# A change to a kernel

A Trainium2 kernel in raw Bass. Each change is traced through the code before it is run; then its result is given, and at the end why.

## The inputs

From the reference program:

~~~python
kernel_name = 'mk_seq_postln_d1_jaxref_r8_cdbf9e'
_drawn_inputs = setup_inputs
def setup_inputs(seed: int=0):
    np.random.seed(seed)
    _w = jnp.asarray
    def _L0_attn_setup():
        import jax, jax.numpy as jnp
        import numpy as np
        N_HEADS = 16
        HEAD_DIM = 64
        DIM = 128
        BATCH = 2
        SEQ = 256
        key = jax.random.key(seed)
        ks = jax.random.split(key, 6)
        hd = N_HEADS * HEAD_DIM
        scale_in = 1.0 / np.sqrt(DIM)
        scale_out = 1.0 / np.sqrt(hd)
        return {'x': jax.random.normal(ks[0], (BATCH, SEQ, DIM), dtype=jnp.float32), 'Wq': jax.random.normal(ks[1], (DIM, hd), dtype=jnp.float32) * scale_in, 'Wk': jax.random.normal(ks[2], (DIM, hd), dtype=jnp.float32) * scale_in, 'Wv': jax.random.normal(ks[3], (DIM, hd), dtype=jnp.float32) * scale_in, 'Wo': jax.random.normal(ks[4], (hd, DIM), dtype=jnp.float32) * scale_out, 'bo': jnp.zeros((DIM,), dtype=jnp.float32)}
    _L0_attn_in = _L0_attn_setup()
    def _L0_ffn_setup():
        import jax, jax.numpy as jnp
        import numpy as np
        TOP_K = 2
        key = jax.random.key(seed)
        k1, k2, k3, k4 = jax.random.split(key, 4)
        B, S, H, F, E = (2, 256, 128, 352, 8)
        hidden_states = jax.random.normal(k1, (B, S, H), dtype=jnp.float32)
        wqkv = jax.random.normal(k2, (3 * E, H), dtype=jnp.float32) * 0.02
        w1 = jax.random.normal(k3, (E, 2 * F, H), dtype=jnp.float32) * 0.02
        w2 = jax.random.normal(k4, (E, H, F), dtype=jnp.float32) * 0.02
        return {'hidden_states': hidden_states, 'wqkv': wqkv, 'w1': w1, 'w2': w2}
    _L0_ffn_in = _L0_ffn_setup()
    _d = {'L0_attn_x': _L0_attn_in['x'], 'L0_attn_Wq': _L0_attn_in['Wq'], 'L0_attn_Wk': _L0_attn_in['Wk'], 'L0_attn_Wv': _L0_attn_in['Wv'], 'L0_attn_Wo': _L0_attn_in['Wo'], 'L0_attn_bo': _L0_attn_in['bo'], 'L0_ffn_wqkv': _L0_ffn_in['wqkv'], 'L0_ffn_w1': _L0_ffn_in['w1'], 'L0_ffn_w2': _L0_ffn_in['w2']}
    _x0 = _d['L0_attn_x']
    _d['L0_attn_x'] = jax.random.normal(jax.random.fold_in(jax.random.key(seed), 1), (2, 1024, 128), dtype=_x0.dtype)
    del _x0
    return _d
def setup_inputs(seed=0):
    import zlib
    import numpy as np
    out = dict(_drawn_inputs(seed))
    spreads = {'L0_attn_bo': (0.0, 0.1)}
    factors = {'L0_ffn_wqkv': 8.0, 'L0_ffn_w1': 8.0, 'L0_ffn_w2': 8.0}
    for name, (base, spread) in spreads.items():
        noise = np.random.default_rng([zlib.crc32(name.encode()), seed]).standard_normal(out[name].shape)
        drawn = base * np.exp(spread * noise) if base else spread * noise
        out[name] = jnp.asarray(drawn.astype(out[name].dtype))
    for name, factor in factors.items():
        out[name] = (out[name] * factor).astype(out[name].dtype)
    return out
~~~

## The kernel

This version passes the check below. Parts that the changes do not touch are left out, as marked.

~~~python
from contextlib import ExitStack
import concourse.bass as bass
from concourse import mybir
ALU = mybir.AluOpType
ACT = mybir.ActivationFunctionType
AX = mybir.AxisListType
F32 = mybir.dt.float32
F32R = mybir.dt.float32r
F16 = mybir.dt.float16
P = 128
B, S, D = 2, 1024, 128
H, HD = 16, 64
E, F = 8, 352
T = B * S // P
TB = S // P
PAIRS = B * H // 2
VW = 2 * HD + 1
EPS = 1e-5
SCALE = HD ** -0.5
EXP_BIAS = 4.0
V_TOP = 32768.0
POOL_COLS = 832
CH = 8
PCH = 2 * CH
LEAD_S = 3
LEAD_M = 14
PRO_MISC = 9
MISC = 10
F_CHUNKS = [(0, 128), (128, 128), (256, 96)]
def load_and_values(nc, io, mem):
    with ExitStack() as ctx:
        sb = lambda name, shape, dt: ctx.enter_context(nc.sbuf_tensor(name, shape, dt))
        sem = lambda name: ctx.enter_context(nc.semaphore(name))
# ... lines 34 to 40 left out
        vps = ctx.enter_context(nc.psum_tensor("vps", [P, 2, 2, 512], F32))
# ... lines 42 to 47 left out
        block = ctx.enter_context(nc.Block())
        @block.sync
        def _(sp):
            sp.dma_start(xT[:], io["xT"]).then_inc(s_xT, 16)
            sp.dma_start(wv[:], io["Wv"]).then_inc(s_wv, 16)
            sp.dma_start(mem["y"][:], io["x"].rearrange("b (t p) d -> p (b t) d", p=P)).then_inc(s_x, 16)
            sp.dma_start(bo[:], io["bo"].rearrange("(a d) -> a d", a=1).broadcast_to([P, D])).then_inc(s_bo, 16)
            for t in range(T):
                sp.wait_ge(s_vhi, 2 * t + 2)
                sp.wait_ge(s_vlo, 2 * t + 2)
                b, i = divmod(t, TB)
                dst = io["v_dram"][b * H // 2:(b + 1) * H // 2, :, i, :].rearrange("j p c -> p j c")
                sp.dma_start(dst, vt[:, t % 2].rearrange("p (j a) c -> p j (a c)", a=2)).then_inc(s_vout[t % 2], 16)
            for k in range(2):
                sp.wait_ge(s_vout[k], 16 * T // 2)
        @block.gpsimd
        def _(pool):
            nc.gpsimd.memset(mem["ident"][:], 0.0).then_inc(s_zero, 1)
            pool.wait_ge(s_zero, 1)
            nc.gpsimd.affine_select(out=mem["ident"][:], in_=mem["ident"][:], compare_op=ALU.not_equal, fill=1.0,
                                    base=0, pattern=[[-1, P]], channel_multiplier=1).then_inc(s_ident, 1)
            pool.wait_ge(s_top, 2)
            nc.gpsimd.partition_all_reduce(alltops[:], tops[:], P, bass.bass_isa.ReduceOp.max).then_inc(s_alltop, 1)
            pool.wait_ge(s_ident, 1)
# ... lines 72 to 99 left out
        def _(act):
            act.wait_ge(s_bound, 3)
            act.wait_ge(s_ones, 1)
            for t in range(T):
                if t >= 2:
                    act.wait_ge(s_vout[t % 2], 16 * (t // 2))
                for h in range(2):
                    act.wait_ge(s_vps, 2 * t + h + 1)
                    part = vt[:, t % 2, h * H // 2:(h + 1) * H // 2, :]
                    nc.scalar.activation(part[:, :, 0:HD], vps[:, t % 2, h, :].rearrange("p (h c) -> p h c", c=HD),
                                         ACT.Copy, scale=mem["vscale"][:, 0:1]).then_inc(s_vhi, 1)
        @block.tensor
        def _(pe):
            pe.wait_ge(s_xT, 16)
            pe.wait_ge(s_wv, 16)
            for t in range(T):
                for h in range(2):
                    if t >= 2:
                        pe.wait_ge(s_vlo, 2 * (t - 2) + h + 1)
                    nc.tensor.matmul(vps[:, t % 2, h, :], xT[:, t * P:(t + 1) * P], wv[:, h * 512:(h + 1) * 512],
                                     start=True, stop=True).then_inc(s_vps, 1)
def attention(nc, io, mem):
    with ExitStack() as ctx:
        sb = lambda name, shape, dt: ctx.enter_context(nc.sbuf_tensor(name, shape, dt))
        sem = lambda name: ctx.enter_context(nc.semaphore(name))
# ... lines 125 to 140 left out
        sps = ctx.enter_context(nc.psum_tensor("sps", [P, 2, 1024], F32))
        mps = ctx.enter_context(nc.psum_tensor("mps", [P, 1024], F32))
        ops = ctx.enter_context(nc.psum_tensor("ops", [P, 512], F32))
        misc = ctx.enter_context(nc.psum_tensor("misc", [P, 512], F32))
        O = ops[:, 0:4 * (HD + 1)].rearrange("p (q c) -> p q c", c=HD + 1)
# ... lines 146 to 148 left out
        s_exp, s_hi = sem("s_exp"), sem("s_hi")
        s_mx, s_subv, s_used, s_oevac = sem("s_mx"), sem("s_subv"), sem("s_used"), sem("s_oevac")
        s_rec, s_init, s_subp = sem("s_rec"), sem("s_init"), sem("s_subp")
        block = ctx.enter_context(nc.Block())
# ... lines 153 to 217 left out
        def _(pe):
# ... lines 219 to 250 left out
            def turn_maxima(a, job, items):
                pe.wait_ge(s_mx, items)
                pe.wait_ge(s_used, job)
                nc.tensor.transpose(misc[0:TB, 0:P], mx[:, a, :], mem["ident"][:]).then_inc(s_misc, 1)
            def turn_output(par, half, job, units):
                pe.wait_ge(s_oevac, units)
                pe.wait_ge(s_used, job)
                for q in range(4):
                    mm = nc.tensor.transpose(misc[:, q * P:(q + 1) * P], mem["ao"][:, par, 4 * half + q, :],
                                             mem["ident"][:])
                mm.then_inc(s_misc, 1)
            def project_output(par, job, loads):
                pe.wait_ge(s_wo, loads)
                pe.wait_ge(s_used, job)
                for q in range(4):
                    mm = nc.tensor.matmul(misc[:, q * P:(q + 1) * P], aoT[:, q, :], mem["wo"][:, par, :],
                                          start=True, stop=True)
                mm.then_inc(s_misc, 1)
            def values(par, a, c, n, pair):
                half, kk = divmod(c, CH // 2)
# ... lines 271 to 277 left out
                for kt in range(2):
                    v = vbuf[:, par, 2 * kk + kt, a, :]
                    for q in range(4):
# ... lines 281 to 285 left out
                        mm = nc.tensor.matmul(O[:, q, :], pl[:, buf, w], v[:, 0:HD + 1], start=False,
                                              stop=(kk == CH // 2 - 1 and kt == 1 and q == 3), skip_group_check=True)
                mm.then_inc(s_pv, 1)
            for pair in range(2):
                for k in range(4):
# ... lines 291 to 332 left out
        @block.scalar
        def _(act):
            def exps(c, n):
                act.wait_ge(s_scores, n + 1)
                buf = q = n if c is None else c
                nc.scalar.activation(p32[:, q % 4, :], sps[:, buf % 2, :], ACT.Exp, bias=EXP_BIAS, scale=SCALE)
                nc.scalar.activation(ph[:, q % 4, :], sps[:, buf % 2, :], ACT.Exp, bias=EXP_BIAS, scale=SCALE).then_inc(s_exp, 1)
            def send_max(par, a, jobs, sent):
                act.wait_ge(s_used, jobs)
                if sent is not None:
                    act.wait_ge(s_negm, sent)
                act.dma_start(q_lm[HD:HD + 1, par, a, :].bitcast(F32),
                              negm[:, a, :].bitcast(F32)).then_inc(s_negm, 16)
            def round_piece(k, job, spread):
                if spread is not None and k == 0:
                    for a in range(2):
                        act.wait_ge(s_head[a], spread)
                act.wait_ge(s_misc, job + 1)
                nc.scalar.copy(hi[:, k // 2, k % 2 * 512:(k % 2 + 1) * 512], misc[:]).then_inc(s_hi, 1)
            for pair in range(2):
                for k in range(4):
# ... lines 354 to 358 left out
            with act.Fori(0, PAIRS // 2) as it:
                for par in range(2):
                    pp = it * 2 + par
                    for s in range(PCH):
# ... lines 363 to 368 left out
                        if s == 10:
                            send_max(1 - par, 0, PRO_MISC + MISC * pp + MISC, 32 * pp + 32)
            act.wait_ge(s_negm, 16 * (2 * PAIRS + 1))
        @block.gpsimd
        def _(pool):
            def low_parts(c, n):
                pool.wait_ge(s_exp, n + 1)
                nc.gpsimd.tensor_tensor(pl[:, c % 4, 0:POOL_COLS], p32[:, c % 4, 0:POOL_COLS],
                                        ph[:, c % 4, 0:POOL_COLS], ALU.subtract).then_inc(s_subp, 1)
            low_parts(0, 0)
            low_parts(1, 1)
            low_parts(2, 2)
            with pool.Fori(0, PAIRS * PCH // 4) as it:
                for s in range(4):
                    low_parts(s + LEAD_S, it * 4 + s + LEAD_S)
        @block.vector
        def _(dve):
            def reduce_max(slot, qt, item):
                dve.wait_ge(s_maxmm, item + 1)
                nc.vector.tensor_reduce(mx[:, slot, qt:qt + 1], mps[:], AX.X, ALU.max).then_inc(s_mx, 1)
            def low_parts(c, n):
                dve.wait_ge(s_exp, n + 1)
                nc.vector.tensor_tensor(pl[:, c % 4, POOL_COLS:], p32[:, c % 4, POOL_COLS:],
                                        ph[:, c % 4, POOL_COLS:], ALU.subtract).then_inc(s_subv, 1)
            def rest_of_piece(k, job, pieces):
                dve.wait_ge(s_hi, pieces)
                cols = slice(k % 2 * 512, (k % 2 + 1) * 512)
                nc.vector.tensor_tensor(lo[:, k // 2, cols], misc[:], hi[:, k // 2, cols],
                                        ALU.subtract).then_inc(s_used, 1)
            def negate_maxima(a, job, sent):
                if sent is not None:
                    dve.wait_ge(s_negm, sent)
                dve.wait_ge(s_misc, job + 1)
                nc.vector.tensor_scalar(negm[:, a, :], misc[0:TB, 0:P], -1.0, None, ALU.mult).then_inc(s_used, 1)
            def take_turned(job):
                dve.wait_ge(s_misc, job + 1)
                nc.vector.tensor_scalar(aoT[:].rearrange("p q t -> p (q t)"), misc[:], mem["vinv"][:, 0:1], None,
                                        ALU.mult).then_inc(s_used, 1)
            def add_output(batch, half, job):
                dve.wait_ge(s_misc, job + 1)
                y = mem["y"][:, bass.ds(batch * TB + 4 * half, 4), :]
                nc.vector.tensor_tensor(y, misc[:].rearrange("p (q d) -> p q d", q=4), y, ALU.add).then_inc(s_used, 1)
            def normalise(par, a, half, unit):
                dve.wait_ge(s_pv, 4 * unit + 4)
                nc.vector.reciprocal(rec[:], O[:, :, HD]).then_inc(s_rec, 1)
                dve.wait_ge(s_rec, unit + 1)
                nc.vector.tensor_tensor(mem["ao"][:, par, 4 * half:4 * half + 4, a * HD:(a + 1) * HD], O[:, :, 0:HD],
                                        rec[:].unsqueeze(2).broadcast_to([P, 4, HD]),
                                        ALU.mult).then_inc(s_oevac, 1)
            nc.vector.memset(k_h1[HD:HD + 1].bitcast(F32), 1.0).then_inc(s_init, 1)
            nc.vector.memset(mem["ao"][:, 1], 0.0).then_inc(s_oevac, 1)
# ... lines 420 to 455 left out
def norm_and_gates(nc, io, mem):
    with ExitStack() as ctx:
        sb = lambda name, shape, dt: ctx.enter_context(nc.sbuf_tensor(name, shape, dt))
        sem = lambda name: ctx.enter_context(nc.semaphore(name))
        sq = sb("sq", [P, T, D], F32)
        st = sb("st", [P, 6, T], F32)
        wg = sb("wg", [P, 3 * E], F32)
        mixed = sb("mixed", [P, T, 3 * E], F32)
        prod = sb("prod", [P, T, E, E], F32)
        pv = sb("pv", [P, T, E, E], F32)
        g = sb("g", [P, 12, T, E], F32)
        one = sb("one", [P, 8, T], F32)
        rank = sb("rank", [P, E], F32)
        tps = ctx.enter_context(nc.psum_tensor("tps", [P, 2, 512], F32))
        gps = ctx.enter_context(nc.psum_tensor("gps", [P, 512], F32))
        s_wg, s_chain, s_sq, s_root = sem("s_wg"), sem("s_chain"), sem("s_sq"), sem("s_root")
        s_x1, s_turn, s_copied, s_mixed = sem("s_x1"), sem("s_turn"), sem("s_copied"), sem("s_mixed")
        s_shift, s_exp = sem("s_shift"), sem("s_exp")
        block = ctx.enter_context(nc.Block())
        @block.sync
        def _(sp):
            sp.dma_start(wg[:], io["wqkvT"]).then_inc(s_wg, 16)
            sp.wait_ge(s_wg, 16)
        @block.tensor
        def _(pe):
            pe.wait_ge(s_x1, 1)
            for t in range(T):
                if t >= 8 and t % 4 == 0:
                    pe.wait_ge(s_copied, t // 4 - 1)
                tr = nc.tensor.transpose(tps[:, t // 4 % 2, t % 4 * P:(t % 4 + 1) * P], mem["y"][:, t, :],
                                         mem["ident"][:])
                if t % 4 == 3:
                    tr.then_inc(s_turn, 1)
            pe.wait_ge(s_wg, 16)
            for t in range(T):
                if t % 4 == 0:
                    pe.wait_ge(s_copied, t // 4 + 1)
                mm = nc.tensor.matmul(gps[:, t * 3 * E:(t + 1) * 3 * E], mem["x1T"][:, t * P:(t + 1) * P], wg[:],
                                      start=True, stop=True)
            mm.then_inc(s_mixed, 1)
        @block.scalar
        def _(act):
            layer_norm_act(nc, act, mem["y"], sq, st, s_chain, s_sq, s_root)
            for k in range(T // 4):
                act.wait_ge(s_turn, k + 1)
                nc.scalar.copy(mem["x1T"][:, k * 512:(k + 1) * 512], tps[:, k % 2, :]).then_inc(s_copied, 1)
            act.wait_ge(s_shift, 1)
            nc.scalar.activation(prod[:], prod[:], ACT.Exp).then_inc(s_exp, 1)
            act.wait_ge(s_shift, 2)
            nc.scalar.activation(one[:, 2, :], one[:, 1, :], ACT.Exp).then_inc(s_exp, 1)
        @block.vector
        def _(dve):
            steps = [0]
            def then(ins):
                steps[0] += 1
                ins.then_inc(s_chain, 1)
                dve.wait_ge(s_chain, steps[0])
            layer_norm_dve(nc, dve, then, mem["y"], mem["y"], sq, st, s_sq, s_root, s_x1)
            for e in range(E):
                last = nc.vector.memset(rank[:, e:e + 1], float(E - e))
            then(last)
            dve.wait_ge(s_mixed, 1)
            then(nc.vector.tensor_copy(mixed[:].rearrange("p t c -> p (t c)"), gps[:, 0:T * 3 * E]))
            q, k, v = (mixed[:, :, i * E:(i + 1) * E] for i in range(3))
            full = [P, T, E, E]
            rows = lambda x: x.unsqueeze(3).broadcast_to(full)
            cols = lambda x: x.unsqueeze(2).broadcast_to(full)
            then(nc.vector.tensor_tensor(prod[:], rows(q), cols(k), ALU.mult))
            then(nc.vector.tensor_reduce(g[:, 0], prod[:], AX.X, ALU.max))
            nc.vector.tensor_tensor(prod[:], prod[:], rows(g[:, 0]), ALU.subtract).then_inc(s_shift, 1)
            dve.wait_ge(s_exp, 1)
            then(nc.vector.tensor_reduce(g[:, 1], prod[:], AX.X, ALU.add))
            then(nc.vector.tensor_tensor(pv[:], prod[:], cols(v), ALU.mult))
            then(nc.vector.tensor_reduce(g[:, 2], pv[:], AX.X, ALU.add))
            then(nc.vector.reciprocal(g[:, 3], g[:, 1]))
            then(nc.vector.tensor_tensor(g[:, 4], g[:, 2], g[:, 3], ALU.mult))
            each = lambda x: x.unsqueeze(2).broadcast_to([P, T, E])
            ranks = rank[:].unsqueeze(1).broadcast_to([P, T, E])
            def largest(logits, top, first, hot, scratch):
                then(nc.vector.tensor_reduce(top, logits, AX.X, ALU.max))
                then(nc.vector.tensor_tensor(scratch, logits, each(top), ALU.is_equal))
                then(nc.vector.tensor_tensor(scratch, scratch, ranks, ALU.mult))
                then(nc.vector.tensor_reduce(first, scratch, AX.X, ALU.max))
                then(nc.vector.tensor_tensor(hot, ranks, each(first), ALU.is_equal))
            largest(g[:, 4], one[:, 4, :], one[:, 5, :], g[:, 5], g[:, 6])
            then(nc.vector.scalar_tensor_tensor(out=g[:, 7], in0=g[:, 5], scalar=-3e38, in1=g[:, 4],
                                                op0=ALU.mult, op1=ALU.add))
            largest(g[:, 7], one[:, 6, :], one[:, 7, :], g[:, 8], g[:, 6])
            nc.vector.tensor_tensor(one[:, 1, :], one[:, 6, :], one[:, 4, :], ALU.subtract).then_inc(s_shift, 1)
            dve.wait_ge(s_exp, 2)
            then(nc.vector.tensor_scalar(one[:, 3, :], one[:, 2, :], 1.0, None, ALU.add))
            then(nc.vector.reciprocal(one[:, 0, :], one[:, 3, :]))
            then(nc.vector.tensor_tensor(one[:, 5, :], one[:, 2, :], one[:, 0, :], ALU.mult))
            then(nc.vector.tensor_tensor(g[:, 9], g[:, 5], each(one[:, 0, :]), ALU.mult))
            then(nc.vector.tensor_tensor(g[:, 10], g[:, 8], each(one[:, 5, :]), ALU.mult))
            then(nc.vector.tensor_tensor(mem["gate"][:], g[:, 9], g[:, 10], ALU.add))
def layer_norm_act(nc, act, src, sq, st, s_chain, s_sq, s_root):
    act.wait_ge(s_chain, 3)
    nc.scalar.activation(sq[:], src[:], ACT.Square).then_inc(s_sq, 1)
    act.wait_ge(s_chain, 5)
    nc.scalar.activation(st[:, 4, :], st[:, 3, :], ACT.Sqrt).then_inc(s_root, 1)
def layer_norm_dve(nc, dve, then, src, dst, sq, st, s_sq, s_root, s_done):
    full = [P, T, D]
    each = lambda x: x.unsqueeze(2).broadcast_to(full)
    then(nc.vector.tensor_reduce(st[:, 0, :], src[:], AX.X, ALU.add))
    then(nc.vector.tensor_scalar(st[:, 1, :], st[:, 0, :], 1.0 / D, None, ALU.mult))
    then(nc.vector.tensor_tensor(src[:], src[:], each(st[:, 1, :]), ALU.subtract))
    dve.wait_ge(s_sq, 1)
    then(nc.vector.tensor_reduce(st[:, 2, :], sq[:], AX.X, ALU.add))
    then(nc.vector.tensor_scalar(st[:, 3, :], st[:, 2, :], 1.0 / D, EPS, ALU.mult, ALU.add))
    dve.wait_ge(s_root, 1)
    then(nc.vector.reciprocal(st[:, 5, :], st[:, 4, :]))
    nc.vector.tensor_tensor(dst[:], src[:], each(st[:, 5, :]), ALU.mult).then_inc(s_done, 1)
def experts(nc, io, mem):
    BL = T // 4
    NC = len(F_CHUNKS)
    UNITS = BL * 2
    with ExitStack() as ctx:
        sb = lambda name, shape, dt: ctx.enter_context(nc.sbuf_tensor(name, shape, dt))
        sem = lambda name: ctx.enter_context(nc.semaphore(name))
        w1 = sb("w1", [P, 2, 2 * F], F32)
        w1_hi = sb("w1_hi", [P, 2, 2 * F], F32R)
        w1_lo = sb("w1_lo", [P, 2, 2 * F], F32R)
        x_hi = sb("x_hi", [P, T * P], F32R)
        x_lo = sb("x_lo", [P, T * P], F32R)
# ... lines 581 to 583 left out
        part = sb("part", [P, 4, D], F32)
        aps = ctx.enter_context(nc.psum_tensor("aps", [P, 3, 512], F32))
        gps = ctx.enter_context(nc.psum_tensor("gps2", [P, 3, 512], F32))
        yps = ctx.enter_context(nc.psum_tensor("yps", [P, 2, 512], F32))
        s_w = [sem("s_we0"), sem("s_we1")]
        s_xhi, s_xlo, s_whi, s_wlo = sem("s_xhi"), sem("s_xlo"), sem("s_whi"), sem("s_wlo")
        s_h, s_silu, s_he, s_y, s_part, s_add = (sem(n) for n in ("s_h", "s_silu", "s_he", "s_y", "s_part", "s_add"))
        block = ctx.enter_context(nc.Block())
        @block.sync
        def _(sp):
            def ready(x):
                return sp.snap(sp.to_reg(x))
            def load(e, par):
                sp.dma_start(w1[:, par, :], io["w1T"][bass.ds(e, 1), :, :].rearrange("o h f -> h (o f)"))\
                    .then_inc(s_w[par], 16)
                sp.dma_start(w2[:, par, 0:2, :], io["w2T"][bass.ds(e, 1), 0:2 * P, :].rearrange(
                    "o (c p) h -> p (o c) h", p=P)).then_inc(s_w[par], 16)
                sp.dma_start(w2[0:F - 2 * P, par, 2, :], io["w2T"][bass.ds(e, 1), 2 * P:F, :].rearrange(
                    "o p h -> (o p) h")).then_inc(s_w[par], 16)
            load(0, 0)
            load(1, 1)
            with sp.Fori(0, E // 2) as it:
                for par in range(2):
                    expert = ready((it * 2 + par + 2) % E)
                    used = ready(it * UNITS + (par + 1) * BL)
                    loaded = ready(it * 48 + 48)
                    sp.wait_ge(s_y, used)
                    sp.wait_ge(s_w[par], loaded)
                    load(expert, par)
            for par in range(2):
                sp.wait_ge(s_w[par], 48 * (E // 2 + 1))
        @block.tensor
        def _(pe):
            def hidden(it, k):
                over, t = divmod(k, UNITS * NC)
                u, c = divmod(t, NC)
                par, bl = divmod(u, BL)
                if bl == 0 and c == 0:
                    pe.wait_ge(s_wlo, (it + over) * 2 + par + 1)
                    pe.wait_ge(s_w[par], (it + over) * 48 + 48)
                off, n = F_CHUNKS[c]
                x = slice(bl * 512, (bl + 1) * 512)
                for out, o in ((aps, off), (gps, F + off)):
                    w = slice(o, o + n)
                    nc.tensor.matmul(out[0:n, t % 3, :], w1_hi[:, par, w], x_hi[:, x], start=True, stop=False)
                    nc.tensor.matmul(out[0:n, t % 3, :], w1_hi[:, par, w], x_lo[:, x], start=False, stop=False)
                    mm = nc.tensor.matmul(out[0:n, t % 3, :], w1_lo[:, par, w], x_hi[:, x], start=False, stop=True)
                mm.then_inc(s_h, 1)
            def down(it, k):
                u, c = divmod(k, NC)
# ... lines 634 to 639 left out
                if c == NC - 1:
                    mm.then_inc(s_y, 1)
            pe.wait_ge(s_xlo, BL)
            hidden(0, 0)
            hidden(0, 1)
            with pe.Fori(0, E // 2) as it:
# ... lines 646 to 649 left out
        def _(act):
            def round_w1(par, n):
                act.wait_ge(s_w[par], n)
                nc.scalar.copy(w1_hi[:, par, :], w1[:, par, :]).then_inc(s_whi, 1)
            for bl in range(BL):
                cols = slice(bl * 512, (bl + 1) * 512)
                nc.scalar.copy(x_hi[:, cols], mem["x1T"][:, cols]).then_inc(s_xhi, 1)
                if bl == 0:
                    round_w1(0, 48)
            def silus(it, k):
                t = k % (UNITS * NC)
                n = F_CHUNKS[t % NC][1]
                act.wait_ge(s_h, it * (UNITS * NC) + k + 1)
                nc.scalar.activation(silu[0:n, t % 3, :], aps[0:n, t % 3, :], ACT.Silu).then_inc(s_silu, 1)
            silus(0, 0)
            silus(0, 1)
            with act.Fori(0, E // 2) as it:
                for k in range(UNITS * NC):
                    silus(it, k + 2)
                    if k == BL // 2 * NC:
                        round_w1(1, it * 48 + 48)
                    if k == (BL + BL // 2) * NC:
                        round_w1(0, it * 48 + 96)
        @block.gpsimd
        def _(pool):
            def rest_of_w1(par, n):
                pool.wait_ge(s_whi, n)
                nc.gpsimd.tensor_tensor(w1_lo[:, par, :], w1[:, par, :], w1_hi[:, par, :],
                                        ALU.subtract).then_inc(s_wlo, 1)
            rest_of_w1(0, 1)
            with pool.Fori(0, E // 2) as it:
                rest_of_w1(1, it * 2 + 2)
                rest_of_w1(0, it * 2 + 3)
        @block.vector
        def _(dve):
            def gated(it, k):
                t = k % (UNITS * NC)
                n = F_CHUNKS[t % NC][1]
                dve.wait_ge(s_silu, it * (UNITS * NC) + k + 1)
                nc.vector.tensor_tensor(he[0:n, t % 3, :], silu[0:n, t % 3, :], gps[0:n, t % 3, :],
                                        ALU.mult).then_inc(s_he, 1)
            def add_unit(it, u):
                par, bl = divmod(u, BL)
                unit = it * UNITS + u
                dve.wait_ge(s_y, unit + 1)
                gate = mem["gate"][:, bl * 4:(bl + 1) * 4, bass.ds(it * 2 + par, 1)].broadcast_to([P, 4, D])
                nc.vector.tensor_tensor(part[:], yps[:, u % 2, :].rearrange("p (q d) -> p q d", q=4), gate,
                                        ALU.mult).then_inc(s_part, 1)
                dve.wait_ge(s_part, unit + 1)
                y = mem["acc"][:, bl * 4:(bl + 1) * 4, :]
                nc.vector.tensor_tensor(y, y, part[:], ALU.add).then_inc(s_add, 1)
            for bl in range(BL):
                cols = slice(bl * 512, (bl + 1) * 512)
                dve.wait_ge(s_xhi, bl + 1)
                nc.vector.tensor_tensor(x_lo[:, cols], mem["x1T"][:, cols], x_hi[:, cols],
                                        ALU.subtract).then_inc(s_xlo, 1)
            gated(0, 0)
            gated(0, 1)
            with dve.Fori(0, E // 2) as it:
# ... lines 709 to 712 left out
def finish(nc, io, mem):
    with ExitStack() as ctx:
        sb = lambda name, shape, dt: ctx.enter_context(nc.sbuf_tensor(name, shape, dt))
        sem = lambda name: ctx.enter_context(nc.semaphore(name))
        sq = sb("sq2", [P, T, D], F32)
        st = sb("st2", [P, 6, T], F32)
        s_chain, s_sq, s_root, s_done, s_out = (sem(n) for n in ("s_chain2", "s_sq2", "s_root2", "s_done", "s_out"))
        block = ctx.enter_context(nc.Block())
        @block.scalar
        def _(act):
            layer_norm_act(nc, act, mem["acc"], sq, st, s_chain, s_sq, s_root)
        @block.vector
        def _(dve):
            steps = [0]
            def then(ins):
                steps[0] += 1
                ins.then_inc(s_chain, 1)
                dve.wait_ge(s_chain, steps[0])
            layer_norm_dve(nc, dve, then, mem["acc"], mem["acc"], sq, st, s_sq, s_root, s_done)
        @block.sync
        def _(sp):
            sp.wait_ge(s_done, 1)
            sp.dma_start(io["out"].rearrange("b (t p) d -> p (b t) d", p=P), mem["acc"][:]).then_inc(s_out, 16)
            sp.wait_ge(s_out, 16)
def bass_transformer_layer_moe(nc, x, xT, Wq, Wk, Wv, Wo, bo, wqkvT, w1T, w2T, out):
    io = dict(x=x, xT=xT, Wq=Wq, Wk=Wk, Wv=Wv, Wo=Wo, bo=bo, wqkvT=wqkvT, w1T=w1T, w2T=w2T, out=out)
    io["v_dram"] = nc.dram_tensor("v_dram", [PAIRS, P, TB, 2 * VW], F16, kind="Internal").ap()
    with ExitStack() as ctx:
        sb = lambda name, shape, dt: ctx.enter_context(nc.sbuf_tensor(name, shape, dt))
        mem = {
            "ident": sb("ident", [P, P], F32),
            "y": sb("y", [P, T, D], F32),
            "ao": sb("ao", [P, 2, TB, P], F32),
            "wo": sb("wo", [P, 2, D], F32),
            "vinv": sb("vinv", [P, 1], F32),
            "vscale": sb("vscale", [P, 1], F32),
        }
        load_and_values(nc, io, mem)
        attention(nc, io, mem)
        mem["x1T"] = sb("x1T", [P, T * P], F32)
        mem["gate"] = sb("gate", [P, T, E], F32)
        norm_and_gates(nc, io, mem)
        mem["acc"] = mem["y"]
        experts(nc, io, mem)
        finish(nc, io, mem)
def kernel(L0_attn_x, L0_attn_Wq, L0_attn_Wk, L0_attn_Wv, L0_attn_Wo, L0_attn_bo, L0_ffn_wqkv, L0_ffn_w1, L0_ffn_w2):
# ... lines 759 to 762 left out
    ins = {
        "x": x,
        "xT": np.ascontiguousarray(x.reshape(B * S, D).T),
        "Wq": L0_attn_Wq, "Wk": L0_attn_Wk, "Wv": L0_attn_Wv, "Wo": L0_attn_Wo, "bo": L0_attn_bo,
        "wqkvT": np.ascontiguousarray(np.asarray(L0_ffn_wqkv).T),
        "w1T": np.ascontiguousarray(np.asarray(L0_ffn_w1).transpose(0, 2, 1)),
# ... lines 769 to 772 left out
    for name, a in ins.items():
        a = np.ascontiguousarray(a)
        arrays[f"in_{name}"] = a
        args.append(nc.dram_tensor(f"in_{name}", a.shape, mybir.dt.from_np(a.dtype), kind="ExternalInput").ap())
    args.append(nc.dram_tensor("out_0", (B, S, D), F32, kind="ExternalOutput").ap())
# ... lines 778 to 781 left out
~~~

## The check

Each version is built for the chip and then run in the instruction-level simulator with its race detector on. The run must end, and the outputs must be finite and agree with the reference within bounds. A version can fail by a data race, a semaphore race, a deadlock, NaN or inf, wrong values, a read of memory that it has not written, or a refusal by the build. The simulator fills memory that was never written with NaN and refuses most reads of bytes that still belong to an earlier tile.

## Change 1, to the kernel above

~~~diff
--- before.py
+++ after.py
@@ -453,139 +453,76 @@
             for half in range(2):
                 take_turned(job + 2 * half)
                 add_output(B - 1, half, job + 2 * half + 1)
-def norm_and_gates(nc, io, mem):
-    with ExitStack() as ctx:
-        sb = lambda name, shape, dt: ctx.enter_context(nc.sbuf_tensor(name, shape, dt))
-        sem = lambda name: ctx.enter_context(nc.semaphore(name))
-        sq = sb("sq", [P, T, D], F32)
-        st = sb("st", [P, 6, T], F32)
-        wg = sb("wg", [P, 3 * E], F32)
-        mixed = sb("mixed", [P, T, 3 * E], F32)
-        prod = sb("prod", [P, T, E, E], F32)
-        pv = sb("pv", [P, T, E, E], F32)
-        g = sb("g", [P, 12, T, E], F32)
-        one = sb("one", [P, 8, T], F32)
-        rank = sb("rank", [P, E], F32)
-        tps = ctx.enter_context(nc.psum_tensor("tps", [P, 2, 512], F32))
-        gps = ctx.enter_context(nc.psum_tensor("gps", [P, 512], F32))
-        s_wg, s_chain, s_sq, s_root = sem("s_wg"), sem("s_chain"), sem("s_sq"), sem("s_root")
-        s_x1, s_turn, s_copied, s_mixed = sem("s_x1"), sem("s_turn"), sem("s_copied"), sem("s_mixed")
-        s_shift, s_exp = sem("s_shift"), sem("s_exp")
-        block = ctx.enter_context(nc.Block())
-        @block.sync
-        def _(sp):
-            sp.dma_start(wg[:], io["wqkvT"]).then_inc(s_wg, 16)
-            sp.wait_ge(s_wg, 16)
-        @block.tensor
-        def _(pe):
-            pe.wait_ge(s_x1, 1)
-            for t in range(T):
-                if t >= 8 and t % 4 == 0:
-                    pe.wait_ge(s_copied, t // 4 - 1)
-                tr = nc.tensor.transpose(tps[:, t // 4 % 2, t % 4 * P:(t % 4 + 1) * P], mem["y"][:, t, :],
-                                         mem["ident"][:])
-                if t % 4 == 3:
-                    tr.then_inc(s_turn, 1)
-            pe.wait_ge(s_wg, 16)
-            for t in range(T):
-                if t % 4 == 0:
-                    pe.wait_ge(s_copied, t // 4 + 1)
-                mm = nc.tensor.matmul(gps[:, t * 3 * E:(t + 1) * 3 * E], mem["x1T"][:, t * P:(t + 1) * P], wg[:],
-                                      start=True, stop=True)
-            mm.then_inc(s_mixed, 1)
-        @block.scalar
-        def _(act):
-            layer_norm_act(nc, act, mem["y"], sq, st, s_chain, s_sq, s_root)
-            for k in range(T // 4):
-                act.wait_ge(s_turn, k + 1)
-                nc.scalar.copy(mem["x1T"][:, k * 512:(k + 1) * 512], tps[:, k % 2, :]).then_inc(s_copied, 1)
-            act.wait_ge(s_shift, 1)
-            nc.scalar.activation(prod[:], prod[:], ACT.Exp).then_inc(s_exp, 1)
-            act.wait_ge(s_shift, 2)
-            nc.scalar.activation(one[:, 2, :], one[:, 1, :], ACT.Exp).then_inc(s_exp, 1)
-        @block.vector
-        def _(dve):
-            steps = [0]
-            def then(ins):
-                steps[0] += 1
-                ins.then_inc(s_chain, 1)
-                dve.wait_ge(s_chain, steps[0])
-            layer_norm_dve(nc, dve, then, mem["y"], mem["y"], sq, st, s_sq, s_root, s_x1)
-            for e in range(E):
-                last = nc.vector.memset(rank[:, e:e + 1], float(E - e))
-            then(last)
-            dve.wait_ge(s_mixed, 1)
-            then(nc.vector.tensor_copy(mixed[:].rearrange("p t c -> p (t c)"), gps[:, 0:T * 3 * E]))
-            q, k, v = (mixed[:, :, i * E:(i + 1) * E] for i in range(3))
-            full = [P, T, E, E]
-            rows = lambda x: x.unsqueeze(3).broadcast_to(full)
-            cols = lambda x: x.unsqueeze(2).broadcast_to(full)
-            then(nc.vector.tensor_tensor(prod[:], rows(q), cols(k), ALU.mult))
-            then(nc.vector.tensor_reduce(g[:, 0], prod[:], AX.X, ALU.max))
-            nc.vector.tensor_tensor(prod[:], prod[:], rows(g[:, 0]), ALU.subtract).then_inc(s_shift, 1)
-            dve.wait_ge(s_exp, 1)
-            then(nc.vector.tensor_reduce(g[:, 1], prod[:], AX.X, ALU.add))
-            then(nc.vector.tensor_tensor(pv[:], prod[:], cols(v), ALU.mult))
-            then(nc.vector.tensor_reduce(g[:, 2], pv[:], AX.X, ALU.add))
-            then(nc.vector.reciprocal(g[:, 3], g[:, 1]))
-            then(nc.vector.tensor_tensor(g[:, 4], g[:, 2], g[:, 3], ALU.mult))
-            each = lambda x: x.unsqueeze(2).broadcast_to([P, T, E])
-            ranks = rank[:].unsqueeze(1).broadcast_to([P, T, E])
-            def largest(logits, top, first, hot, scratch):
-                then(nc.vector.tensor_reduce(top, logits, AX.X, ALU.max))
-                then(nc.vector.tensor_tensor(scratch, logits, each(top), ALU.is_equal))
-                then(nc.vector.tensor_tensor(scratch, scratch, ranks, ALU.mult))
-                then(nc.vector.tensor_reduce(first, scratch, AX.X, ALU.max))
-                then(nc.vector.tensor_tensor(hot, ranks, each(first), ALU.is_equal))
-            largest(g[:, 4], one[:, 4, :], one[:, 5, :], g[:, 5], g[:, 6])
-            then(nc.vector.scalar_tensor_tensor(out=g[:, 7], in0=g[:, 5], scalar=-3e38, in1=g[:, 4],
-                                                op0=ALU.mult, op1=ALU.add))
-            largest(g[:, 7], one[:, 6, :], one[:, 7, :], g[:, 8], g[:, 6])
-            nc.vector.tensor_tensor(one[:, 1, :], one[:, 6, :], one[:, 4, :], ALU.subtract).then_inc(s_shift, 1)
-            dve.wait_ge(s_exp, 2)
-            then(nc.vector.tensor_scalar(one[:, 3, :], one[:, 2, :], 1.0, None, ALU.add))
-            then(nc.vector.reciprocal(one[:, 0, :], one[:, 3, :]))
-            then(nc.vector.tensor_tensor(one[:, 5, :], one[:, 2, :], one[:, 0, :], ALU.mult))
-            then(nc.vector.tensor_tensor(g[:, 9], g[:, 5], each(one[:, 0, :]), ALU.mult))
-            then(nc.vector.tensor_tensor(g[:, 10], g[:, 8], each(one[:, 5, :]), ALU.mult))
-            then(nc.vector.tensor_tensor(mem["gate"][:], g[:, 9], g[:, 10], ALU.add))
-def layer_norm_act(nc, act, src, sq, st, s_chain, s_sq, s_root):
-    act.wait_ge(s_chain, 3)
-    nc.scalar.activation(sq[:], src[:], ACT.Square).then_inc(s_sq, 1)
-    act.wait_ge(s_chain, 5)
-    nc.scalar.activation(st[:, 4, :], st[:, 3, :], ACT.Sqrt).then_inc(s_root, 1)
-def layer_norm_dve(nc, dve, then, src, dst, sq, st, s_sq, s_root, s_done):
-    full = [P, T, D]
-    each = lambda x: x.unsqueeze(2).broadcast_to(full)
-    then(nc.vector.tensor_reduce(st[:, 0, :], src[:], AX.X, ALU.add))
-    then(nc.vector.tensor_scalar(st[:, 1, :], st[:, 0, :], 1.0 / D, None, ALU.mult))
-    then(nc.vector.tensor_tensor(src[:], src[:], each(st[:, 1, :]), ALU.subtract))
-    dve.wait_ge(s_sq, 1)
-    then(nc.vector.tensor_reduce(st[:, 2, :], sq[:], AX.X, ALU.add))
-    then(nc.vector.tensor_scalar(st[:, 3, :], st[:, 2, :], 1.0 / D, EPS, ALU.mult, ALU.add))
-    dve.wait_ge(s_root, 1)
-    then(nc.vector.reciprocal(st[:, 5, :], st[:, 4, :]))
-    nc.vector.tensor_tensor(dst[:], src[:], each(st[:, 5, :]), ALU.mult).then_inc(s_done, 1)
-def experts(nc, io, mem):
+def layer_norm(nc, src, stats, mv, rstd, sems, offset, then):
+    s_var, s_root, s_rstd, s_normed = sems
+    def statistics(dve, g):
+        tiles = range(4 * g, 4 * g + 4)
+        for t in tiles:
+            ins = nc.vector.bn_stats(stats[:, t, :], src[:, t, :])
+        then(ins)
+        for t in tiles:
+            ins = nc.vector.bn_aggr(mv[:, t, :], stats[:, t, :])
+        then(ins)
+        nc.vector.tensor_scalar(mv[:, 4 * g:4 * g + 4, 1:2], mv[:, 4 * g:4 * g + 4, 1:2], EPS, None,
+                                ALU.add).then_inc(s_var, 1)
+    def reciprocal(dve, g):
+        dve.wait_ge(s_root, offset + g + 1)
+        nc.vector.reciprocal(rstd[:, 4 * g:4 * g + 4], rstd[:, 4 * g:4 * g + 4]).then_inc(s_rstd, 1)
+    def vector(dve):
+        statistics(dve, 0)
+        for g in range(1, T // 4):
+            statistics(dve, g)
+            reciprocal(dve, g - 1)
+        reciprocal(dve, T // 4 - 1)
+    def root(act, g):
+        act.wait_ge(s_var, offset + g + 1)
+        nc.scalar.activation(rstd[:, 4 * g:4 * g + 4], mv[:, 4 * g:4 * g + 4, 1], ACT.Sqrt).then_inc(s_root, 1)
+    def apply(pool):
+        for g in range(T // 4):
+            pool.wait_ge(s_rstd, offset + g + 1)
+            for t in range(4 * g, 4 * g + 4):
+                nc.gpsimd.tensor_scalar(src[:, t, :], src[:, t, :], mv[:, t, 0:1], rstd[:, t:t + 1],
+                                        ALU.subtract, ALU.mult).then_inc(s_normed, 1)
+    return vector, root, apply
+def mixture(nc, io, mem):
     BL = T // 4
     NC = len(F_CHUNKS)
     UNITS = BL * 2
     with ExitStack() as ctx:
         sb = lambda name, shape, dt: ctx.enter_context(nc.sbuf_tensor(name, shape, dt))
         sem = lambda name: ctx.enter_context(nc.semaphore(name))
+        y = mem["y"]
+        stats = sb("stats", [P, T, 6], F32)
+        mv = sb("mv", [P, T, 2], F32)
+        rstd = sb("rstd", [P, T], F32)
+        wg = sb("wg", [P, 3 * E], F32)
+        mixed = sb("mixed", [P, T, 3 * E], F32)
+        prod = sb("prod", [P, T, E, E], F32)
+        pv = sb("pv", [P, T, E, E], F32)
+        g = sb("g", [P, 9, T, E], F32)
+        one = sb("one", [P, 5, T], F32)
+        rank = sb("rank", [P, E], F32)
+        gate = sb("gate", [P, T, E], F32)
+        x1T = sb("x1T", [P, T * P], F32)
+        x_hi = sb("x_hi", [P, T * P], F32R)
+        x_lo = sb("x_lo", [P, T * P], F32R)
         w1 = sb("w1", [P, 2, 2 * F], F32)
         w1_hi = sb("w1_hi", [P, 2, 2 * F], F32R)
         w1_lo = sb("w1_lo", [P, 2, 2 * F], F32R)
-        x_hi = sb("x_hi", [P, T * P], F32R)
-        x_lo = sb("x_lo", [P, T * P], F32R)
         w2 = sb("w2", [P, 2, NC, D], F32)
         silu = sb("silu", [P, 3, 512], F32)
         he = sb("he", [P, 3, 512], F32)
         part = sb("part", [P, 4, D], F32)
         aps = ctx.enter_context(nc.psum_tensor("aps", [P, 3, 512], F32))
-        gps = ctx.enter_context(nc.psum_tensor("gps2", [P, 3, 512], F32))
+        gps = ctx.enter_context(nc.psum_tensor("gps", [P, 3, 512], F32))
         yps = ctx.enter_context(nc.psum_tensor("yps", [P, 2, 512], F32))
+        tps = yps
+        mps = gps[:, 2, 0:T * 3 * E]
         s_w = [sem("s_we0"), sem("s_we1")]
+        s_wg, s_chain = sem("s_wg"), sem("s_chain")
+        norm_sems = s_var, s_root, s_rstd, s_normed = [sem(n) for n in ("s_var", "s_root", "s_rstd", "s_normed")]
+        s_turn, s_copied, s_mixmm, s_mixed = sem("s_turn"), sem("s_copied"), sem("s_mixmm"), sem("s_mixed")
+        s_shift, s_gexp, s_out = sem("s_shift"), sem("s_gexp"), sem("s_out")
         s_xhi, s_xlo, s_whi, s_wlo = sem("s_xhi"), sem("s_xlo"), sem("s_whi"), sem("s_wlo")
         s_h, s_silu, s_he, s_y, s_part, s_add = (sem(n) for n in ("s_h", "s_silu", "s_he", "s_y", "s_part", "s_add"))
         block = ctx.enter_context(nc.Block())
@@ -600,6 +537,7 @@
                     "o (c p) h -> p (o c) h", p=P)).then_inc(s_w[par], 16)
                 sp.dma_start(w2[0:F - 2 * P, par, 2, :], io["w2T"][bass.ds(e, 1), 2 * P:F, :].rearrange(
                     "o p h -> (o p) h")).then_inc(s_w[par], 16)
+            sp.dma_start(wg[:], io["wqkvT"]).then_inc(s_wg, 16)
             load(0, 0)
             load(1, 1)
             with sp.Fori(0, E // 2) as it:
@@ -612,8 +550,29 @@
                     load(expert, par)
             for par in range(2):
                 sp.wait_ge(s_w[par], 48 * (E // 2 + 1))
+            out = io["out"].rearrange("b (t p) d -> p (b t) d", p=P)
+            for k in range(T // 4):
+                sp.wait_ge(s_normed, T + 4 * k + 4)
+                sp.dma_start(out[:, 4 * k:4 * k + 4, :], y[:, 4 * k:4 * k + 4, :]).then_inc(s_out, 16)
+            sp.wait_ge(s_out, 16 * (T // 4))
         @block.tensor
         def _(pe):
+            for t in range(T):
+                k = t // 4
+                if k >= 2 and t % 4 == 0:
+                    pe.wait_ge(s_copied, k - 1)
+                    pe.wait_ge(s_xlo, k - 1)
+                pe.wait_ge(s_normed, t + 1)
+                tr = nc.tensor.transpose(tps[:, k % 2, t % 4 * P:(t % 4 + 1) * P], y[:, t, :], mem["ident"][:])
+                if t % 4 == 3:
+                    tr.then_inc(s_turn, 1)
+            pe.wait_ge(s_wg, 16)
+            for t in range(T):
+                if t % 4 == 0:
+                    pe.wait_ge(s_copied, t // 4 + 1)
+                mm = nc.tensor.matmul(mps[:, t * 3 * E:(t + 1) * 3 * E], x1T[:, t * P:(t + 1) * P], wg[:],
+                                      start=True, stop=True)
+            mm.then_inc(s_mixmm, 1)
             def hidden(it, k):
                 over, t = divmod(k, UNITS * NC)
                 u, c = divmod(t, NC)
@@ -642,6 +601,7 @@
             pe.wait_ge(s_xlo, BL)
             hidden(0, 0)
             hidden(0, 1)
+            pe.wait_ge(s_mixed, 1)
             with pe.Fori(0, E // 2) as it:
                 for k in range(UNITS * NC):
                     hidden(it, k + 2)
@@ -651,11 +611,21 @@
             def round_w1(par, n):
                 act.wait_ge(s_w[par], n)
                 nc.scalar.copy(w1_hi[:, par, :], w1[:, par, :]).then_inc(s_whi, 1)
-            for bl in range(BL):
-                cols = slice(bl * 512, (bl + 1) * 512)
-                nc.scalar.copy(x_hi[:, cols], mem["x1T"][:, cols]).then_inc(s_xhi, 1)
-                if bl == 0:
-                    round_w1(0, 48)
+            def take_turned(k):
+                cols = slice(k * 512, (k + 1) * 512)
+                act.wait_ge(s_turn, k + 1)
+                nc.scalar.copy(x_hi[:, cols], tps[:, k % 2, :]).then_inc(s_xhi, 1)
+                nc.scalar.copy(x1T[:, cols], tps[:, k % 2, :]).then_inc(s_copied, 1)
+            _, root, _ = layer_norm(nc, y, stats, mv, rstd, norm_sems, 0, None)
+            for k in range(T // 4):
+                root(act, k)
+                if k >= 2:
+                    take_turned(k - 2)
+            take_turned(T // 4 - 2)
+            take_turned(T // 4 - 1)
+            round_w1(0, 48)
+            act.wait_ge(s_mixmm, 1)
+            nc.scalar.copy(mixed[:].rearrange("p t c -> p (t c)"), mps).then_inc(s_mixed, 1)
             def silus(it, k):
                 t = k % (UNITS * NC)
                 n = F_CHUNKS[t % NC][1]
@@ -663,6 +633,10 @@
                 nc.scalar.activation(silu[0:n, t % 3, :], aps[0:n, t % 3, :], ACT.Silu).then_inc(s_silu, 1)
             silus(0, 0)
             silus(0, 1)
+            act.wait_ge(s_shift, 1)
+            nc.scalar.activation(prod[:], prod[:], ACT.Exp).then_inc(s_gexp, 1)
+            act.wait_ge(s_shift, 2)
+            nc.scalar.activation(g[:, 4], g[:, 4], ACT.Exp).then_inc(s_gexp, 1)
             with act.Fori(0, E // 2) as it:
                 for k in range(UNITS * NC):
                     silus(it, k + 2)
@@ -670,18 +644,28 @@
                         round_w1(1, it * 48 + 48)
                     if k == (BL + BL // 2) * NC:
                         round_w1(0, it * 48 + 96)
+            _, root, _ = layer_norm(nc, y, stats, mv, rstd, norm_sems, T // 4, None)
+            for k in range(T // 4):
+                root(act, k)
         @block.gpsimd
         def _(pool):
             def rest_of_w1(par, n):
                 pool.wait_ge(s_whi, n)
                 nc.gpsimd.tensor_tensor(w1_lo[:, par, :], w1[:, par, :], w1_hi[:, par, :],
                                         ALU.subtract).then_inc(s_wlo, 1)
+            layer_norm(nc, y, stats, mv, rstd, norm_sems, 0, None)[2](pool)
             rest_of_w1(0, 1)
             with pool.Fori(0, E // 2) as it:
                 rest_of_w1(1, it * 2 + 2)
                 rest_of_w1(0, it * 2 + 3)
+            layer_norm(nc, y, stats, mv, rstd, norm_sems, T // 4, None)[2](pool)
         @block.vector
         def _(dve):
+            steps = [0]
+            def then(ins):
+                steps[0] += 1
+                ins.then_inc(s_chain, 1)
+                dve.wait_ge(s_chain, steps[0])
             def gated(it, k):
                 t = k % (UNITS * NC)
                 n = F_CHUNKS[t % NC][1]
@@ -692,48 +676,64 @@
                 par, bl = divmod(u, BL)
                 unit = it * UNITS + u
                 dve.wait_ge(s_y, unit + 1)
-                gate = mem["gate"][:, bl * 4:(bl + 1) * 4, bass.ds(it * 2 + par, 1)].broadcast_to([P, 4, D])
-                nc.vector.tensor_tensor(part[:], yps[:, u % 2, :].rearrange("p (q d) -> p q d", q=4), gate,
+                weight = gate[:, bl * 4:(bl + 1) * 4, bass.ds(it * 2 + par, 1)].broadcast_to([P, 4, D])
+                nc.vector.tensor_tensor(part[:], yps[:, u % 2, :].rearrange("p (q d) -> p q d", q=4), weight,
                                         ALU.mult).then_inc(s_part, 1)
                 dve.wait_ge(s_part, unit + 1)
-                y = mem["acc"][:, bl * 4:(bl + 1) * 4, :]
-                nc.vector.tensor_tensor(y, y, part[:], ALU.add).then_inc(s_add, 1)
+                rows = y[:, bl * 4:(bl + 1) * 4, :]
+                nc.vector.tensor_tensor(rows, rows, part[:], ALU.add).then_inc(s_add, 1)
+            layer_norm(nc, y, stats, mv, rstd, norm_sems, 0, then)[0](dve)
             for bl in range(BL):
                 cols = slice(bl * 512, (bl + 1) * 512)
                 dve.wait_ge(s_xhi, bl + 1)
-                nc.vector.tensor_tensor(x_lo[:, cols], mem["x1T"][:, cols], x_hi[:, cols],
+                nc.vector.tensor_tensor(x_lo[:, cols], tps[:, bl % 2, :], x_hi[:, cols],
                                         ALU.subtract).then_inc(s_xlo, 1)
+            for e in range(E):
+                last = nc.vector.memset(rank[:, e:e + 1], float(E - e))
+            then(last)
+            q, k, v = (mixed[:, :, i * E:(i + 1) * E] for i in range(3))
+            full = [P, T, E, E]
+            rows = lambda x: x.unsqueeze(3).broadcast_to(full)
+            cols = lambda x: x.unsqueeze(2).broadcast_to(full)
+            dve.wait_ge(s_mixed, 1)
+            then(nc.vector.tensor_tensor(prod[:], rows(q), cols(k), ALU.mult))
+            then(nc.vector.tensor_reduce(g[:, 0], prod[:], AX.X, ALU.max))
+            nc.vector.tensor_tensor(prod[:], prod[:], rows(g[:, 0]), ALU.subtract).then_inc(s_shift, 1)
             gated(0, 0)
+            dve.wait_ge(s_gexp, 1)
+            nc.vector.tensor_tensor(pv[:], prod[:], cols(v), ALU.mult)
+            then(nc.vector.tensor_reduce(g[:, 1], prod[:], AX.X, ALU.add))
+            nc.vector.tensor_reduce(g[:, 2], pv[:], AX.X, ALU.add)
+            then(nc.vector.reciprocal(g[:, 3], g[:, 1]))
+            then(nc.vector.tensor_tensor(g[:, 3], g[:, 2], g[:, 3], ALU.mult))
+            each = lambda x: x.unsqueeze(2).broadcast_to([P, T, E])
+            ranks = rank[:].unsqueeze(1).broadcast_to([P, T, E])
+            then(nc.vector.tensor_reduce(one[:, 0, :], g[:, 3], AX.X, ALU.max))
+            nc.vector.tensor_tensor(g[:, 4], g[:, 3], each(one[:, 0, :]), ALU.subtract).then_inc(s_shift, 1)
+            def largest(logits, top, first, hot, scratch):
+                then(nc.vector.tensor_tensor(scratch, logits, each(top), ALU.is_equal))
+                then(nc.vector.tensor_tensor(scratch, scratch, ranks, ALU.mult))
+                then(nc.vector.tensor_reduce(first, scratch, AX.X, ALU.max))
+                then(nc.vector.tensor_tensor(hot, ranks, each(first), ALU.is_equal))
+            largest(g[:, 3], one[:, 0, :], one[:, 1, :], g[:, 5], g[:, 6])
+            then(nc.vector.scalar_tensor_tensor(out=g[:, 7], in0=g[:, 5], scalar=-3e38, in1=g[:, 3],
+                                                op0=ALU.mult, op1=ALU.add))
             gated(0, 1)
+            then(nc.vector.tensor_reduce(one[:, 2, :], g[:, 7], AX.X, ALU.max))
+            largest(g[:, 7], one[:, 2, :], one[:, 3, :], g[:, 8], g[:, 6])
+            then(nc.vector.tensor_tensor(g[:, 5], g[:, 5], g[:, 8], ALU.add))
+            dve.wait_ge(s_gexp, 2)
+            then(nc.vector.tensor_tensor(g[:, 6], g[:, 4], g[:, 5], ALU.mult))
+            then(nc.vector.tensor_reduce(one[:, 4, :], g[:, 6], AX.X, ALU.add))
+            then(nc.vector.reciprocal(one[:, 3, :], one[:, 4, :]))
+            then(nc.vector.tensor_tensor(gate[:], g[:, 6], each(one[:, 3, :]), ALU.mult))
             with dve.Fori(0, E // 2) as it:
                 for k in range(UNITS * NC):
                     gated(it, k + 2)
                     if k % NC == NC - 1:
                         add_unit(it, k // NC)
-def finish(nc, io, mem):
-    with ExitStack() as ctx:
-        sb = lambda name, shape, dt: ctx.enter_context(nc.sbuf_tensor(name, shape, dt))
-        sem = lambda name: ctx.enter_context(nc.semaphore(name))
-        sq = sb("sq2", [P, T, D], F32)
-        st = sb("st2", [P, 6, T], F32)
-        s_chain, s_sq, s_root, s_done, s_out = (sem(n) for n in ("s_chain2", "s_sq2", "s_root2", "s_done", "s_out"))
-        block = ctx.enter_context(nc.Block())
-        @block.scalar
-        def _(act):
-            layer_norm_act(nc, act, mem["acc"], sq, st, s_chain, s_sq, s_root)
-        @block.vector
-        def _(dve):
-            steps = [0]
-            def then(ins):
-                steps[0] += 1
-                ins.then_inc(s_chain, 1)
-                dve.wait_ge(s_chain, steps[0])
-            layer_norm_dve(nc, dve, then, mem["acc"], mem["acc"], sq, st, s_sq, s_root, s_done)
-        @block.sync
-        def _(sp):
-            sp.wait_ge(s_done, 1)
-            sp.dma_start(io["out"].rearrange("b (t p) d -> p (b t) d", p=P), mem["acc"][:]).then_inc(s_out, 16)
-            sp.wait_ge(s_out, 16)
+            dve.wait_ge(s_add, E * BL)
+            layer_norm(nc, y, stats, mv, rstd, norm_sems, T // 4, then)[0](dve)
 def bass_transformer_layer_moe(nc, x, xT, Wq, Wk, Wv, Wo, bo, wqkvT, w1T, w2T, out):
     io = dict(x=x, xT=xT, Wq=Wq, Wk=Wk, Wv=Wv, Wo=Wo, bo=bo, wqkvT=wqkvT, w1T=w1T, w2T=w2T, out=out)
     io["v_dram"] = nc.dram_tensor("v_dram", [PAIRS, P, TB, 2 * VW], F16, kind="Internal").ap()
@@ -749,12 +749,7 @@
         }
         load_and_values(nc, io, mem)
         attention(nc, io, mem)
-        mem["x1T"] = sb("x1T", [P, T * P], F32)
-        mem["gate"] = sb("gate", [P, T, E], F32)
-        norm_and_gates(nc, io, mem)
-        mem["acc"] = mem["y"]
-        experts(nc, io, mem)
-        finish(nc, io, mem)
+        mixture(nc, io, mem)
 def kernel(L0_attn_x, L0_attn_Wq, L0_attn_Wk, L0_attn_Wv, L0_attn_Wo, L0_attn_bo, L0_ffn_wqkv, L0_ffn_w1, L0_ffn_w2):
     import numpy as np
     import concourse.bacc as bacc
~~~

### Trace

1. Hunks in order.
- `norm_and_gates`, `layer_norm_act`/`layer_norm_dve`, `experts` and `finish` merge into `layer_norm` and `mixture`. `stats`, `mv`, `rstd` are new, `g` has 9 rows and `one` 5. `tps = yps`, and `mps = gps[:, 2, 0:T * 3 * E]`.
- Sync loads `wg` first. It stores `y` in four parts after `s_normed` (`s_out`).
- PE transposes `y` into `tps`, mixes into `mps`, and waits on `s_mixed` before its loop.
- ACT runs `root` and `take_turned` (`x_hi` and `x1T`, both from `tps`), copies `mixed`, does two Exps, then the second `root` set.
- Pool applies the norm per tile, before and after `rest_of_w1`.
- DVE does statistics, `x_lo` from `tps`, gate arithmetic between `gated` calls, then the second norm.
- The top level calls `mixture` only.

2. Space. PSUM takes 3 + 3 + 2 = 8 banks, exactly the bank count; the attention tensors belong to an exited context. The new SBUF tensors sum to roughly 75 KiB per partition, far from the limit.

3. First norm on DVE. For g=0, four `bn_stats` write `stats[:, 0..3, :]`. `then(ins)` marks the last one and waits; the queue is in order, and the passing `rank` memsets use one mark the same way. `bn_aggr` writes `mv` mean and variance, then `tensor_scalar` adds EPS to `mv[..., 1:2]` with `s_var`. ACT waits `offset + g + 1`, writes `rstd` and increments `s_root`. DVE waits on that, inverts in place and increments `s_rstd`; Pool then uses `mv[:, t, 0:1]` and `rstd[:, t:t + 1]`. Mean precedes the EPS add, which precedes `s_rstd`, so every byte is written before it is read. Both Pool scalars are fp32 [P, 1] SBUF operands, and Pool touches no PSUM.

4. Can the first phase lock? ACT order is root 0, 1, 2, take_turned 0, root 3, take_turned 1, 2, 3. take_turned 0 needs `s_turn` 1, thus `s_normed` 4, thus `s_rstd` 1, which is `reciprocal(0)` after root 0. DVE reaches `reciprocal(3)` needing `s_root` 4, issued after take_turned 0, which depends on no later DVE work. PE group 2 needs `s_copied` 1 and `s_xlo` 1; `x_lo(0)` follows `reciprocal(3)`. Group 3 needs 2 and 2. There is no cycle.

5. Bank reuse of `tps`. PE rewrites bank 0 at t=8 after `s_copied >= 1` (the last ACT read) and `s_xlo >= 1` (the DVE read). `down` first writes `yps` after `pe.wait_ge(s_xlo, BL)` and after the mixing waits reached `s_copied` 4. PE against the readers is closed both ways.

6. The two readers of `tps` against each other. ACT:
`nc.scalar.copy(x_hi[:, cols], tps[:, k % 2, :]).then_inc(s_xhi, 1)`
`nc.scalar.copy(x1T[:, cols], tps[:, k % 2, :]).then_inc(s_copied, 1)`
DVE: `dve.wait_ge(s_xhi, bl + 1)`, then `x_lo` reads `tps[:, bl % 2, :]`. Does anything order the x1T copy with the DVE read? DVE waits on `s_xhi` only, never on `s_copied`; ACT does not wait on `s_xlo`.
- k=0: DVE must first pass `reciprocal(3)`, which needs root 3, issued on ACT after the x1T copy. That separates the pair.
- k=1: root 3 precedes take_turned 1. `s_xhi` 2 frees DVE just as ACT starts its second read of bank 1, unless `x_lo(0)` delays DVE.
- k=2: PE fills bank 0 after `s_xlo` 1; ACT copies x_hi and sets `s_xhi` 3. DVE, with only `x_lo(1)` before it, can start on bank 0 while ACT reads that bank a second time, all 128 partitions, 512 columns.
- k=3: the same on bank 1.
The Trainium skill's PSUM page says that two engines on one bank and quadrant at once raise PSUM_COLLISION, ScalarE-read with VectorE-read included, and that the readers mostly get wrong data. The passing code took `x_lo` from `mem["x1T"]` in SBUF, so this pairing is new. Its printed `misc` accesses show the ordered form: ACT's single copy increments `s_hi`, then DVE reads. The finding is an unordered same-bank pair. The bytes are only read, so it counts if the checker tracks bank conflicts for reads.

7. `mps` in `gps` bank 2. Sixteen matmuls with `start=True` use columns 24t to 24t+23, ending at 384. Each is a whole group, so clearing the bits harms none. `hidden(0, 0)` and `hidden(0, 1)` write banks 0 and 1; `hidden(0, 2)` writes bank 2 after `pe.wait_ge(s_mixed, 1)`, which ACT sets when its copy ends. ACT reads bank 2 while PE writes banks 0 and 1, which differ.

8. Startup through `gated`. ACT does `round_w1(0, 48)`, then the mixed copy, silu 0 and silu 1. Pool finishes the norm, waits `s_whi` 1 and sets `s_wlo` 1, so hidden 0 can start. DVE subtracts into `prod` (`s_shift` 1) before `gated(0, 0)`. ACT's Exp follows and DVE waits `s_gexp` 1. `s_shift` 2 is set before `gated(0, 1)`; ACT's second Exp leads to its loop. No wait needs a later trip of the waiter.

9. Gate values. `pv` is unmarked, but the marked `g[:, 1]` reduction behind it is waited on before `pv` is read; likewise `g[:, 2]` before the reciprocal of `g[:, 1]`. `g[:, 4]` becomes exp(logit - max); `g[:, 5] + g[:, 8]` selects two experts; dividing by the sum gives 1/(1+e) and e/(1+e), as before. `one[:, 3]` is reused after its last reader was waited on. The values agree.

10. Second norm. `s_add` reaches 4 × 8 = 32 = `E * BL`. Offset 4 makes the waits 5 to 8. Earlier Pool reads of `mv` and `rstd` reach DVE and ACT through `s_normed`, `s_turn` and `s_xhi`. Sync waits 20, 24, 28, 32 on `s_normed`, which ends at 32; `s_out` ends at 64. The `down` waits are partly left out, and the diff leaves those lines alone.

11. Weighing. Buffers, counts, arithmetic and wait cycles close. The one open place is step 6: ACT's `x1T` copy and DVE's `x_lo` read share a PSUM bank with no order, most likely overlapping at k=2 and k=3. The expectation is a bank conflict reported there; the doubt is whether a pair of reads is counted.

Verdict before the run: it fails with a data race (chance of passing: 45 in 100).

### Result

The version failed with a data race.

~~~text
PsumBankConflict: PSUM bank conflict (core 0): DVE READ(yps) and the earlier Activation READ(yps) both use PSUM bank 7, partitions 0-31, and nothing orders them: the earlier instruction is Activation instruction #663 and engine DVE is only synchronized with Activation instructions through #662.
Prior Instruction I-3561 : ACT TensorCopy out=[dt.float32@x1T_set+512:[[2048, 128], [1, 512]]] in=[dt.float32@yps_set+512:[[1024, 128], [1, 512]]]  update:S[s_copied]++1
Current Instruction I-3821 : DVE TensorTensor wait:S[s_xhi]>=2 out=[dt.float32r@x_lo_set+512:[[2048, 128], [1, 512]]] in=[dt.float32@yps_set+512:[[1024, 128], [1, 512]], dt.float32r@x_hi_set+512:[[2048, 128], [1, 512]]] op=AluOpType.subtract  update:S[s_xlo]++1
~~~

## Trying a fix

Step 6 found it, and the message reports its k=1 case: DVE's wait on `s_xhi` reaching 2 covers Activation through #662, while #663, the `x1T` copy, still reads bank 7. DVE must also wait for `s_copied` to reach `bl + 1`, set by that second read.

~~~diff
--- before.py
+++ after.py
@@ -687,4 +687,5 @@
                 cols = slice(bl * 512, (bl + 1) * 512)
                 dve.wait_ge(s_xhi, bl + 1)
+                dve.wait_ge(s_copied, bl + 1)
                 nc.vector.tensor_tensor(x_lo[:, cols], tps[:, bl % 2, :], x_hi[:, cols],
                                         ALU.subtract).then_inc(s_xlo, 1)
~~~

Each `x_lo` read now follows both ACT reads of its bank, and PE still waits for both readers before rewriting it. ACT reaches `s_copied` `bl + 1` without needing `x_lo(bl)`; for groups 2 and 3, PE needs only `x_lo(0)` and `x_lo(1)`. So no wait cycle or count changes. A later fault in the gate or second norm could have been hidden, but the printed waits there close. Chance of passing: 86 in 100.

The patched version passed the check.

The run confirms that one added wait on `s_copied` clears the reported conflict; the patched version was not run on a chip. It cures the fault. Since ACT's queue is in order, the kept `s_xhi` wait is now implied. The patch gives up only the overlap of DVE's read with ACT's second read. Issuing the `x1T` copy before the `x_hi` copy would mend it too, untested here.

## Why change 1 failed

The deciding rule, which the checker enforces and the Trainium skill's PSUM page states, is that two engines may not access one bank and quadrant unordered, even when both only read. Before the change ACT alone read `tps`, with one copy per bank filling. On a chip an overlap does harm: that page measured a ScalarE read with a VectorE read raising the error on 20 of 20 executes. This kernel's overlap on a chip is not run.

The trace in hindsight. The verdict before the run was right. Step 6 decided it: the two ACT reads, the wait on `s_xhi` alone, and the separation of `k = 0` by root 3.

Step 11 expects the report too late, at the trips "most likely overlapping at k=2 and k=3": the reported pair is `k = 1`, a trip that step 6 had left open with "unless `x_lo(0)` delays DVE". The check goes by order, so that delay gives no protection, and the message does not say which trips would overlap in time.

The result settles step 11's doubt about "whether a pair of reads is counted": it is. The counts of steps 2 and 10 hold on recount: 8 banks, `s_add` 32, `s_normed` 32, `s_out` 64. Step 10 set aside the `down` waits as partly left out. The trace named no second fault, and the patched version showed none in the check.

To carry over. When a change makes a second engine access a PSUM bank, check that something orders that access against every access of the other engine to the same bank and quadrant; two reads conflict as well. A wait on the instruction that produces the needed operand leaves open any later access by that engine, unless another wait orders it, as root 3 did at `k = 0`.
